# A change to a kernel

A Trainium2 kernel in raw Bass for eight cores. Each change is traced through the code before it is run; then its result is given, and at the end why.

## The inputs

From the reference program:

~~~python
kernel_name = 'mk_prb_d1_jaxref_1024_64761f'
def setup_inputs(seed: int = 0):
    np.random.seed(seed)
    _w = jnp.asarray
    def _L0_attn_setup():
        import jax, jax.numpy as jnp
        import numpy as np
        key = jax.random.key(seed)
        ks = jax.random.split(key, 5)
        B, T, D = (4, 4096, 1024)
        x = jax.random.normal(ks[0], (B, T, D), dtype=jnp.float32)
        Wqkv = jax.random.normal(ks[1], (D, 3 * D), dtype=jnp.float32) * D ** (-0.5)
        bqkv = jax.random.normal(ks[2], (3 * D,), dtype=jnp.float32) * 0.02
        Wout = jax.random.normal(ks[3], (D, D), dtype=jnp.float32) * D ** (-0.5)
        bout = jax.random.normal(ks[4], (D,), dtype=jnp.float32) * 0.02
        return {'x': x, 'Wqkv': Wqkv, 'bqkv': bqkv, 'Wout': Wout, 'bout': bout}
    _L0_attn_in = _L0_attn_setup()
    def _L0_ffn_setup():
        import jax, jax.numpy as jnp
        import numpy as np
        D_IN, D_HID = (1024, 4096)
        def _ternary(key, shape):
            return jax.random.randint(key, shape, -1, 2).astype(jnp.float32)
        def _tlin(x, w, s):
            return jnp.einsum('bsi,oi->bso', x, w) * s
        key = jax.random.key(seed)
        ks = jax.random.split(key, 12)
        inv = lambda fan: 1.0 / np.sqrt(fan).astype(np.float32)
        return {'x': jax.random.normal(ks[0], (4, 2048, D_IN), dtype=jnp.float32), 'w1_w': _ternary(ks[1], (D_HID, D_IN)), 'w1_s': jax.random.uniform(ks[2], (D_HID,), dtype=jnp.float32) * inv(D_IN), 'w2_w': _ternary(ks[3], (D_HID, D_IN)), 'w2_s': jax.random.uniform(ks[4], (D_HID,), dtype=jnp.float32) * inv(D_IN), 'h1_w': _ternary(ks[5], (D_HID, D_HID)), 'h1_s': jax.random.uniform(ks[6], (D_HID,), dtype=jnp.float32) * inv(D_HID), 'h2_w': _ternary(ks[7], (D_HID, D_HID)), 'h2_s': jax.random.uniform(ks[8], (D_HID,), dtype=jnp.float32) * inv(D_HID), 'w3_w': _ternary(ks[9], (D_IN, D_HID)), 'w3_s': jax.random.uniform(ks[10], (D_IN,), dtype=jnp.float32) * inv(D_HID)}
    _L0_ffn_in = _L0_ffn_setup()
    _d = {
        "L0_attn_x": _L0_attn_in["x"],
        "L0_attn_Wqkv": _L0_attn_in["Wqkv"],
        "L0_attn_bqkv": _L0_attn_in["bqkv"],
        "L0_attn_Wout": _L0_attn_in["Wout"],
        "L0_attn_bout": _L0_attn_in["bout"],
        "L0_ffn_w1_w": _L0_ffn_in["w1_w"],
        "L0_ffn_w1_s": _L0_ffn_in["w1_s"],
        "L0_ffn_w2_w": _L0_ffn_in["w2_w"],
        "L0_ffn_w2_s": _L0_ffn_in["w2_s"],
        "L0_ffn_h1_w": _L0_ffn_in["h1_w"],
        "L0_ffn_h1_s": _L0_ffn_in["h1_s"],
        "L0_ffn_h2_w": _L0_ffn_in["h2_w"],
        "L0_ffn_h2_s": _L0_ffn_in["h2_s"],
        "L0_ffn_w3_w": _L0_ffn_in["w3_w"],
        "L0_ffn_w3_s": _L0_ffn_in["w3_s"],
    }
    _x0 = _d["L0_attn_x"]
    _d["L0_attn_x"] = jax.random.normal(jax.random.fold_in(jax.random.key(seed), 1), (4, 4096, 1024), dtype=_x0.dtype)
    del _x0
    return _d
~~~

## The kernel

This version passes the check below. Parts that the changes do not touch are left out, as marked.

~~~python
import numpy as np
import ml_dtypes
import concourse.bass as bass
import concourse.mybir as mybir
from concourse.bass_utils import run_bass_kernel_spmd
from contextlib import ExitStack
F32 = mybir.dt.float32
BF16 = mybir.dt.bfloat16
F16 = mybir.dt.float16
AF = mybir.ActivationFunctionType
ALU = mybir.AluOpType
B, T, D, H = 4, 4096, 1024, 4096
NCORES = 8
TT = 1024
DC = D // 128
HC = H // 128
EPS = 1e-5
f32 = np.float32
TILES = [2, 3, 0, 1]
PIECES = [(0, 0, 512), (0, 512, 512), (1, 0, 1024), (2, 0, 1024), (3, 0, 1024)]
QP = (3, 4)
NORMS = [("k", 0), ("k", 1), ("k", 2), ("k", 3), ("q", 3), ("k", 4), ("q", 4)]
LAYER_GROUPS = [16, 16, 4]
LAYER_BASE = [0, 16, 32]
NG = 36
OPERAND = [
# ... lines 27 to 30 left out
RESULT = [{11: 7, 12: 8, 21: 9, 22: 10}, {11: 2, 12: 5, 21: 4, 22: 6}]
WO_FROM = 8
NR = 9
class Ring:
    def __init__(self):
        self.items = []
        self.at = {}
    def add(self, key):
        self.at[key] = len(self.items)
        self.items.append(key)
# ... lines 41 to 43 left out
        for kind in ("k", "q", "v"):
# ... lines 45 to 57 left out
def psum_order():
    place, before, last = {}, {}, {}
    def use(key, *banks):
        place[key] = banks
        before[key] = []
        for b in banks:
            if last.get(b) is not None and last[b] not in before[key]:
                before[key].append(last[b])
            last[b] = key
    def pair(n):
        return 2 * n, 2 * n + 1
    def stats(p):
        half = (p,) if p < 2 else (0, 1)
        use(("sum", p, 0), *[2 + h for h in half])
        use(("ssq", p, 0), *[4 + h for h in half])
    stats(0)
    for p, (_, lo, n) in enumerate(PIECES):
        half = (p,) if p < 2 else (0, 1)
        for oc in range(DC):
            if p < 2:
                use(("k", p, oc), (6, 7, 0, 1)[oc % 4])
            else:
                use(("k", p, oc), *pair((3, 0)[oc % 2]))
            if p < 4 and oc == (3 if p == 0 else 1):
                stats(p + 1)
        use(("kn", p, 0), *[4 + h for h in half])
        for oc in range(DC):
            if p in QP:
                use(("q", p, oc), *pair((3, 0, 1)[oc % 3]))
        if p in QP:
            use(("qn", p, 0), 2, 3)
        for oc in range(DC):
            if p < 2:
                use(("v", p, oc), (6, 7, 0, 1)[oc % 4])
            else:
                use(("v", p, oc), *pair((3, 0, 2 if p in QP else 1)[oc % 3]))
    for t in range(2):
        for n in range(HC):
            use(("w1", t, n), *pair((1, 2, 3, 0)[(2 * n) % 4]))
            use(("w2", t, n), *pair((1, 2, 3, 0)[(2 * n + 1) % 4]))
            if t == 0 and n % 2 and n // 2 >= WO_FROM:
                m = n - 1 - 2 * WO_FROM
                use(("wo", 0, m), *pair((1, 2, 3, 0)[m % 4]))
                use(("wo", 0, m + 1), *pair((1, 2, 3, 0)[(m + 1) % 4]))
        use(("st", t, 0), 0, 1)
        use(("st", t, 1), 2, 3)
    return place, before
def build_program():
    nc = bass.Bass("TRN2", target_bir_lowering=False, dynamic_dma_scratch_size=4096)
    x_hbm = nc.dram_tensor("x_fm", [D, T], F32, kind="ExternalInput").ap()
    wqkv = nc.dram_tensor("wqkv_t", [12, 128, 2048], F32, kind="ExternalInput").ap()
    wout = nc.dram_tensor("wout_t", [4, 128, 2048], F32, kind="ExternalInput").ap()
    w1 = nc.dram_tensor("w1_t", [16, 128, 2048], F32, kind="ExternalInput").ap()
    w2 = nc.dram_tensor("w2_t", [16, 128, 2048], F32, kind="ExternalInput").ap()
    h1 = nc.dram_tensor("h1_t", [64, 128, 2048], F32, kind="ExternalInput").ap()
    h2 = nc.dram_tensor("h2_t", [64, 128, 2048], F32, kind="ExternalInput").ap()
    w3 = nc.dram_tensor("w3_t", [16, 128, 2048], F32, kind="ExternalInput").ap()
    consts = nc.dram_tensor("consts", [128, 168], F32, kind="ExternalInput").ap()
    ones_h = nc.dram_tensor("ones_bf", [128, 128], BF16, kind="ExternalInput").ap()
    out_h = nc.dram_tensor("out_fm", [D, T // 2], F32, kind="ExternalOutput").ap()
    part_h = nc.dram_tensor("part_fm", [D, T // 2], F32).ap()
    xn1_h = nc.dram_tensor("xn1", [128, DC * TT], F16).ap()
    RING = ring_order()
    PLACE, BEFORE = psum_order()
    with ExitStack() as ctx:
        en = ctx.enter_context
        cst = en(nc.sbuf_tensor("cst", [128, 168], F32))
        ones_sb = en(nc.sbuf_tensor("ones_sb", [128, 128], BF16))
        kv_acc = en(nc.sbuf_tensor("kv_acc", [128, 8], F32))
        kvp = en(nc.sbuf_tensor("kvp", [128, 8], F32))
        blk = en(nc.sbuf_tensor("blk", [128, 11 * 8192], F16))
        ring = en(nc.sbuf_tensor("ring", [128, NR * 2048], F16))
        ta = en(nc.sbuf_tensor("ta", [128, 512], F32))
        tb = en(nc.sbuf_tensor("tb", [128, 512], F32))
        tu = en(nc.sbuf_tensor("tu", [128, 512], F32))
        ps = en(nc.psum_tensor("ps", [128, 4096], F32))
        BK, BV, BO, S1C, S2C, H1C, H2C, S3C = 8, 16, 24, 32, 64, 96, 128, 160
        def block(b, lo=0, n=8192):
            return blk[:, b * 8192 + lo:b * 8192 + lo + n]
        def chunk(b, c, n=1):
            return block(b, c * 512, n * 512)
        def f32_at(b, lo, n):
            return block(b, lo // 2, 2 * n).bitcast(F32)
        xs = [blk[:, j * 2048:(j + 1) * 2048].bitcast(F32) for j in range(10)]
        xb = [block(2, 4096 + j * 1024, 1024).bitcast(BF16) for j in range(2)]
# ... lines 143 to 155 left out
        xn_buf = [block(9), block(10)]
# ... lines 157 to 160 left out
        quads = blk[:, :].rearrange("p (b c t) -> p b c t", b=11, c=16)
        def rows(buf, c, n=TT):
            return buf[:, c * n:(c + 1) * n]
        def slot(pos, n=2048):
            return ring[:, (pos % NR) * 2048:(pos % NR) * 2048 + n]
        def area(key):
            banks = PLACE[key]
            return ps[:, banks[0] * 512:(banks[-1] + 1) * 512]
        def halves(key):
            return [ps[:, b * 512:(b + 1) * 512] for b in PLACE[key]]
        def seg(ap, p):
            _, lo, n = PIECES[p]
            return ap[:, lo:lo + n]
        def steps(ap, p):
            _, lo, n = PIECES[p]
            return [ap[:, c:c + 512] for c in range(lo, lo + n, 512)]
        def bank(k, G):
            n = {1: 0, 2: 0, 6: 1, 7: 1, 4: 1}.get(k, 2 + G % 2)
            return ps[:, n * 512:(n + 1) * 512]
        def sem(name):
            return en(nc.semaphore(name))
        s_ini, s_one = sem("s_ini"), sem("s_one")
        s_x = [sem(f"s_x{j}") for j in range(14)]
        s_w = [sem(f"s_w{j}") for j in range(NR)]
        s_xo = [sem(f"s_xo{j}") for j in range(4)]
        s_po = [sem(f"s_po{j}") for j in range(4)]
        s_save = sem("s_save")
        s_load = sem("s_load")
        s_pt = [sem(f"s_pt{j}") for j in range(8)]
        s_ot = [sem(f"s_ot{j}") for j in range(8)]
        s_sum, s_ssq, s_nrm, s_wo = sem("s_sum"), sem("s_ssq"), sem("s_nrm"), sem("s_wo")
        s_mm = {kind: sem("s_mm_" + kind) for kind in ("k", "q", "v", "w1", "w2")}
        s_P = {k: sem(f"s_P{k}") for k in range(1, 8)}
        s_take = {kind: sem("s_take_" + kind) for kind in ("k", "q", "v")}
        s_sqx, s_sqk = sem("s_sqx"), sem("s_sqk")
        s_u2, s_ln, s_rstd = sem("s_u2"), sem("s_ln"), sem("s_rstd")
        s_kln, s_rk, s_qln, s_rq = sem("s_kln"), sem("s_rk"), sem("s_qln"), sem("s_rq")
        s_sil, s_a = sem("s_sil"), sem("s_a")
        s_g = {q: sem(f"s_g{q}") for q in (11, 12, 21, 22)}
        s_set, s_xb, s_mean, s_var, s_ub = sem("s_set"), sem("s_xb"), sem("s_mean"), sem("s_var"), sem("s_ub")
        s_sqp, s_kp = sem("s_sqp"), sem("s_kp")
        s_na, s_xn, s_tp, s_tm, s_kv = sem("s_na"), sem("s_xn"), sem("s_tp"), sem("s_tm"), sem("s_kv")
        s_qs, s_qk, s_A, s_add = sem("s_qs"), sem("s_qk"), sem("s_A"), sem("s_add")
        s_S = {n: sem(f"s_S{n}") for n in range(1, 5)}
        s_T = {n: sem(f"s_T{n}") for n in range(1, 5)}
        s_b, s_u3, s_c22, s_c21, s_c12 = sem("s_b"), sem("s_u3"), sem("s_c22"), sem("s_c21"), sem("s_c12")
        s_y = {q: sem(f"s_y{q}") for q in (11, 12, 21, 22)}
        X_FILL = {}
        count = [0] * 10
        for p in range(5):
            for c in range(DC):
                if p < 2:
                    X_FILL[(p, c)] = (c - c % 2 if p else 10 + c // 2), 16
                    count[c] = 16 * (c % 2 == 0)
                else:
# ... lines 216 to 218 left out
        def x_slot(p, c):
            return xs[(PIECES[p][0] * DC + c) % 10]
        def x_landed(eng, p, c):
            j, value = X_FILL[(p, c)]
            eng.wait_ge(s_x[j], value)
            return seg(x_slot(p, c), p)
        def group_of(t, layer, j):
            return t * NG + LAYER_BASE[layer] + j
        def where(G):
            t, g = divmod(G, NG)
            layer = 0 if g < 16 else 1 if g < 32 else 2
            return t, layer, g - LAYER_BASE[layer]
        def result_count(G):
            t, layer, j = where(G)
            return t * 32 + LAYER_BASE[layer] + j + 1
        def y_count(G):
            t, layer, j = where(G)
            return t * 4 + j + 1
        def t_count(t, layer, q):
            return t * 12 + layer * 4 + q + 1
# ... lines 239 to 272 left out
        for pos, (kind, _, _) in enumerate(RING.items):
# ... lines 274 to 276 left out
        def landed(eng, key):
            pos = RING.at[key]
            eng.wait_ge(s_w[pos % NR], fills[pos])
            return slot(pos)
        def weight_source(kind, i, n):
            if kind in ("k", "q", "v"):
                return wqkv[{"q": 0, "k": 4, "v": 8}[kind] + n, :, :]
            if kind in ("w1", "w2", "wo"):
                return {"w1": w1, "w2": w2, "wo": wout}[kind][n, :, :]
            quarter = ("A11", "A21", "A22", "A12").index(kind)
            layer, j = where(n)[1:]
            return (h1, h2, w3)[layer][j * 4 + quarter, :, :]
        def pool_program(po):
            for pos, (kind, i, n) in enumerate(RING.items):
                if kind == "S1":
                    continue
                if pos == 0:
                    po.wait_ge(s_x[11], 16)
                if pos == 2:
                    po.wait_ge(s_x[4], 16)
                if pos >= NR:
                    po.wait_ge(*ring_done(pos - NR))
                    if RING.items[pos - NR][0] == "S1":
                        po.wait_ge(s_S[2], ring_done(pos - NR)[1])
                po.dma_start(out=slot(pos), in_=weight_source(kind, i, n)).then_inc(s_w[pos % NR], 16)
        def out_rows(j, q):
            return j + (4 if q in (21, 22) else 0)
        Y = [(t, j, q) for t in range(2) for j in range(4) for q in (11, 22, 21, 12)]
        Y_AT = {key: n for n, key in enumerate(Y)}
        def y_place(t, j, q):
            r, col = out_rows(j, q), t * TT + (512 if q in (12, 22) else 0)
            return slice(r * 128, (r + 1) * 128), slice(col, col + 512)
        def sp_program(sp):
            sp.dma_start(out=ones_sb[:, :], in_=ones_h).then_inc(s_one, 16)
            for p in range(2):
                if p == 1:
                    sp.dma_start(out=cst[:, :], in_=consts).then_inc(s_ini, 16)
                    sp.wait_ge(s_x[12], 16)
                t0 = TILES[0] * TT + p * 512
                for c in range(0, DC, 2):
                    sp.dma_start(out=blk[:, c * 2048:(c + 2) * 2048].bitcast(F32).rearrange("p (c t) -> p c t", c=2)
                                 [:, :, p * 512:(p + 1) * 512],
                                 in_=x_hbm[c * 128:(c + 2) * 128, t0:t0 + 512].rearrange("(c p) t -> p c t", c=2)
                                 ).then_inc(s_x[X_FILL[(p, c)][0]], 16)
            for p in range(2, 5):
                i = PIECES[p][0]
                for c in range(DC):
                    n = i * DC + c
                    if n >= 10:
                        sp.wait_ge(s_xn, n - 9 + DC)
                    sp.dma_start(out=xs[n % 10], in_=x_hbm[c * 128:(c + 1) * 128, TILES[i] * TT:(TILES[i] + 1) * TT]
                                 ).then_inc(s_x[n % 10], 16)
            sp.wait_ge(s_xn, 5 * DC)
            sp.dma_start(out=xn1_h, in_=xn_buf[1]).then_inc(s_save, 16)
            sp.wait_ge(s_save, 16)
            sp.wait_ge(s_mm["v"], 5 * DC)
            def load_x(n):
                t, c = divmod(n, DC)
                if n >= 4:
                    sp.wait_ge(s_po[n % 4], 16 * (n // 4))
                sp.dma_start(out=xo[n % 4], in_=x_hbm[c * 128:(c + 1) * 128, t * TT:(t + 1) * TT]
                             ).then_inc(s_xo[n % 4], 16)
            for n in range(3):
                load_x(n)
            for n in range(2 * DC):
                t, c = divmod(n, DC)
                sp.wait_ge(s_add, n + 1)
                sp.dma_start(out=part_h[c * 128:(c + 1) * 128, t * TT:(t + 1) * TT], in_=xo[n % 4]
                             ).then_inc(s_po[n % 4], 16)
                if n + 3 < 2 * DC:
                    load_x(n + 3)
            for j in range(4):
                sp.wait_ge(s_po[j], 64)
            def load_part(n):
                t, j, q = Y[n]
                r, col = y_place(t, j, q)
                sp.dma_start(out=pt[n % 8], in_=part_h[r, col]).then_inc(s_pt[n % 8], 16)
            for t in range(2):
                sp.wait_ge(s_P[7], group_of(t, 1, 15) + 1)
                if t == 0:
                    sp.wait_ge(s_P[2], group_of(0, 1, 15) + 1)
                    sp.dma_start(out=xn_buf[0], in_=xn1_h).then_inc(s_load, 16)
                for n in range(16 * t, 16 * t + 8):
                    load_part(n)
                for n in range(16 * t, 16 * t + 16):
                    _, j, q = Y[n]
                    r, col = y_place(t, j, q)
                    sp.wait_ge(s_y[q], t * 4 + j + 1)
                    sp.dma_start(out=out_h[r, col], in_=ot[n % 8]).then_inc(s_ot[n % 8], 16)
                    if n + 8 < 16 * t + 16:
                        load_part(n + 8)
            for j in range(8):
                sp.wait_ge(s_ot[j], 64)
        def pe_program(pe):
            def room(key):
                for old in BEFORE[key]:
                    if old[0] == "st":
                        products_taken(old)
                    else:
                        pe.wait_ge(*taken(old))
            def products_taken(key):
                last = group_of(key[1], 2, 3)
                if key[2] == 0:
                    pe.wait_ge(s_y[11], y_count(last))
                    pe.wait_ge(s_c21, last + 1)
                else:
                    pe.wait_ge(s_c12, last + 1)
            def stat_pair(p, j):
                J = p * 4 + j
                if j == 0:
                    room(("sum", p, 0))
                    room(("ssq", p, 0))
                pe.wait_ge(s_xb, J + 1)
                for out, src in zip(halves(("sum", p, 0)), steps(xb[J % 2], p)):
                    m = pe.matmul(out, ones_sb[:, :], src, start=(j == 0), stop=(j == 3))
                m.then_inc(s_sum, 1)
                pe.wait_ge(s_sqp, J + 1)
                for out, src in zip(halves(("ssq", p, 0)), steps(sq[J % 2], p)):
                    m = pe.matmul(out, ones_sb[:, :], src, start=(j == 0), stop=(j == 3))
                m.then_inc(s_ssq, 1)
            def norm_pair(kind, p, j):
                key = (kind + "n", p, 0)
                if j == 0:
                    room(key)
                J = NORMS.index((kind, p)) * 4 + j
                pe.wait_ge(s_kp, J + 1)
                for out, src in zip(halves(key), steps(kp[j], p)):
                    m = pe.matmul(out, ones_sb[:, :], src, start=(j == 0), stop=(j == 3))
                m.then_inc(s_nrm, 1)
            def out_tile(kind, p, oc):
                i = PIECES[p][0]
                w = landed(pe, (kind, i, oc // 2))
                room((kind, p, oc))
                for kc in range(DC):
                    if oc == 0 and kind == "k":
                        pe.wait_ge(s_xn, p * DC + kc + 1)
                    lo = kc * 256 + oc % 2 * 128
                    for out, src in zip(halves((kind, p, oc)), steps(rows(xn_buf[i % 2], kc), p)):
                        m = pe.matmul(out, w[:, lo:lo + 128], src, start=(kc == 0), stop=(kc == DC - 1))
                m.then_inc(s_mm[kind], 1)
            def first_tiles():
                for oc in range(4):
                    room(("k", 0, oc))
                w = [landed(pe, ("k", 0, oc // 2)) for oc in range(4)]
                for kc in range(DC):
                    if kc in (3, 5, 7):
                        stat_pair(1, kc // 2 - 1)
                    pe.wait_ge(s_xn, kc + 1)
                    for oc in range(4):
                        lo = kc * 256 + oc % 2 * 128
                        m = pe.matmul(halves(("k", 0, oc))[0], w[oc][:, lo:lo + 128],
                                      steps(rows(xn_buf[0], kc), 0)[0], start=(kc == 0), stop=(kc == DC - 1))
                        if kc == DC - 1:
                            m.then_inc(s_mm["k"], 1)
            def hidden1(t):
                xn = xn_buf[0]
                if t == 1:
                    pe.wait_ge(s_load, 16)
                for u in range(16):
                    a = landed(pe, ("w1", t, u))
                    b = landed(pe, ("w2", t, u))
                    for jo in range(2):
                        n = 2 * u + jo
                        for kind, w in (("w1", a), ("w2", b)):
                            p = halves((kind, t, n))
                            room((kind, t, n))
                            for kc in range(DC):
                                for h in range(2):
                                    m = pe.matmul(p[h], w[:, kc * 256 + jo * 128:kc * 256 + (jo + 1) * 128],
                                                  rows(xn, kc)[:, h * 512:(h + 1) * 512],
                                                  start=(kc == 0), stop=(kc == DC - 1))
                            m.then_inc(s_mm[kind], 1)
                    if t == 0 and u >= WO_FROM:
                        attention_out(*divmod(u - WO_FROM, 4))
            def attention_out(s, u):
                w = landed(pe, ("wo", s, u))
                for jo in range(2):
# ... lines 454 to 456 left out
                    for kc in range(DC):
                        if u == 0 and jo == 0:
                            pe.wait_ge(s_qk, s * DC + kc + 1)
                        for h in range(2):
                            m = pe.matmul(p[h], w[:, kc * 256 + jo * 128:kc * 256 + (jo + 1) * 128],
# ... lines 462 to 464 left out
            def product(k, G, w, first):
                t, layer, j = where(G)
                for kc in range(16):
                    if j == 0 and k in (1, 2, 3):
                        quad = {1: 11, 2: 21, 3: 22}[k]
                        if layer > 0:
                            pe.wait_ge(s_g[quad], t * 32 + LAYER_BASE[layer - 1] + kc + 1)
                        else:
                            pe.wait_ge(s_A, t * HC + 2 * kc + (1 if k == 1 else 2))
                    if j == 0 and k >= 4 and kc % 4 == 0:
                        pe.wait_ge(s_T[{4: 4, 5: 1, 6: 2, 7: 3}[k]], t_count(t, layer, kc // 4))
                    m = pe.matmul(bank(k, G), w[:, kc * 128:(kc + 1) * 128], chunk(OPERAND[layer][k], kc),
                                  start=(first and kc == 0), stop=(kc == 15),
                                  skip_group_check=not first)
                m.then_inc(s_P[k], 1)
            def finish(G):
                t, _, g = G // NG, 0, G % NG
                pe.wait_ge(s_u3, G + 1)
                product(4, G, slot(RING.at[("A22", t, g)]), False)
                pe.wait_ge(s_c22, G + 1)
                pe.wait_ge(s_S[4], G + 1)
                product(3, G, slot(RING.at[("A12", t, g)]), False)
# ... lines 487 to 510 left out
                product(2, G, landed(pe, ("A12", t, g)), False)
                pe.wait_ge(s_b, G + 1)
                pe.wait_ge(s_S[3], G + 1)
                product(7, G, slot(RING.at[("A21", t, g)]), False)
                if g == NG - 1:
                    finish(G)
            pe.wait_ge(s_one, 16)
            for j in range(4):
                stat_pair(0, j)
            first_tiles()
            stat_pair(1, 3)
            for oc in range(4, DC):
                out_tile("k", 0, oc)
            for oc in range(DC):
                out_tile("v", 0, oc)
                if oc >= 4:
                    norm_pair("k", 0, oc - 4)
            for p in range(1, 5):
                for oc in range(DC):
                    out_tile("k", p, oc)
                    if p < 4 and oc % 2:
                        stat_pair(p + 1, oc // 2)
                normed = "k"
                if p in QP:
                    for oc in range(DC):
                        out_tile("q", p, oc)
                        if oc < 4:
                            norm_pair("k", p, oc)
                    normed = "q"
                for oc in range(DC):
                    out_tile("v", p, oc)
                    if oc < 4:
                        norm_pair(normed, p, oc)
            for t in range(2):
                hidden1(t)
                for g in range(NG):
                    group(t * NG + g)
        def act_program(ac):
            def square_x(p, c):
                J = p * 4 + c // 2
                src = x_landed(ac, p, c)
                if c % 2 == 0 and J >= 2:
                    ac.wait_ge(s_ssq, J - 1)
                out = sq_odd[J % 2] if c % 2 else sq[J % 2]
                ac.activation(seg(out, p), src, AF.Square).then_inc(s_sqx, 1)
            def rstd(p):
                mean, r, u = seg(tmp_f, p), seg(rstd_b, p), seg(u_b, p)
                ac.wait_ge(s_mean, p + 1)
                ac.activation(u, mean, AF.Square).then_inc(s_u2, 1)
                ac.wait_ge(s_var, p + 1)
                ac.activation(r, r, AF.Ln, bias=f32(EPS)).then_inc(s_ln, 1)
                ac.wait_ge(s_ln, p + 1)
                ac.activation(r, r, AF.Exp, scale=f32(-0.5)).then_inc(s_rstd, 1)
            def take(kind, p, oc):
                i = PIECES[p][0]
                dst, bias0, value = {"k": (kbuf, BK, p * DC + oc + 1), "v": (vbuf, BV, p * DC + oc + 1),
                                     "q": (qbuf[i - 2], 0, (p - 3) * DC + oc + 1)}[kind]
                dst = seg(rows(dst, oc), p)
                if kind != "q" and i > 0:
                    ac.wait_ge(s_tp, (i - 1) * DC + oc + 1)
                ac.wait_ge(s_mm[kind], value)
                ac.activation(dst, area((kind, p, oc)), AF.Identity,
                              bias=cst[:, bias0 + oc:bias0 + oc + 1]).then_inc(s_take[kind], 1)
                if kind == "v":
                    return
                n, j = NORMS.index((kind, p)), oc // 2
                if oc % 2 == 0 and n > 0:
                    ac.wait_ge(s_nrm, n * 4 + j - 3)
                if oc % 2 and n * 4 + j > 0:
                    ac.wait_ge(s_kp, n * 4 + j)
                ac.wait_ge(s_take[kind], value)
                ac.activation(seg(kp_odd if oc % 2 else kp[j], p), dst, AF.Square).then_inc(s_sqk, 1)
            def inverse_norm(kind, p):
                dst, s_mid, s_out, value = {"k": (rstdn_b, s_kln, s_rk, p + 1),
                                            "q": (rq_b, s_qln, s_rq, p - 2)}[kind]
                dst = seg(dst, p)
                if kind == "k" and p > 1:
                    ac.wait_ge(s_kv, PIECES[p][0] * DC)
                if kind == "q" and p > 3:
                    ac.wait_ge(s_qs, DC)
                ac.wait_ge(s_nrm, NORMS.index((kind, p)) * 4 + 4)
                ac.activation(dst, area((kind + "n", p, 0)), AF.Ln).then_inc(s_mid, 1)
                ac.wait_ge(s_mid, value)
                ac.activation(dst, dst, AF.Exp, scale=f32(-0.5)).then_inc(s_out, 1)
            def gate(t):
                if t == 1:
                    ac.wait_ge(s_y[21], 4)
                    ac.wait_ge(s_y[12], 4)
                for n in range(HC):
                    v = t * HC + n
                    ac.wait_ge(s_mm["w1"], v + 1)
                    if n > 1:
                        ac.wait_ge(s_A, v - 1)
                    ac.activation(sil[n % 2], area(("w1", t, n)), AF.Silu,
                                  scale=cst[:, S1C + n:S1C + n + 1]).then_inc(s_sil, 1)
# ... lines 606 to 617 left out
            def rest(G):
                results(G, 22, tu[:, :], (s_c22, G + 1))
                results(G, 21, ta[:, :], (s_c21, G + 1))
            def group(G):
# ... lines 622 to 626 left out
                if g > 0:
                    if where(G - 1)[1] < 2:
                        ac.wait_ge(s_g[21], result_count(G - 1))
                    else:
                        ac.wait_ge(s_y[21], y_count(G - 1))
                else:
                    ac.wait_ge(s_A, (t + 1) * HC)
                ac.activation(ta[:, :], bank(1, G), AF.Identity).then_inc(s_a, 1)
                if g > 0:
                    results(G - 1, 12, tb[:, :], (s_c12, G))
                results(G, 11, bank(1, G), (s_P[2], G + 1))
            for c in range(DC):
                square_x(0, c)
            rstd(0)
            for c in range(DC):
                square_x(1, c)
            ac.wait_ge(s_ini, 16)
            for oc in range(DC):
                if oc == 3:
                    rstd(1)
                take("k", 0, oc)
            for oc in range(DC):
                take("v", 0, oc)
            inverse_norm("k", 0)
            for p in range(1, 5):
                for oc in range(DC):
                    take("k", p, oc)
                    if p < 4:
                        square_x(p + 1, oc)
                if p < 4:
                    rstd(p + 1)
                normed = "k"
                if p in QP:
                    for oc in range(DC):
                        take("q", p, oc)
                        if oc == 4:
                            inverse_norm("k", p)
                    normed = "q"
                for oc in range(DC):
                    take("v", p, oc)
                    if oc == 4:
                        inverse_norm(normed, p)
            for t in range(2):
                gate(t)
                for g in range(NG):
                    group(t * NG + g)
        def dve_program(ve):
            def stat_pair(p, j):
                J = p * 4 + j
                a = x_landed(ve, p, 2 * j)
                b = x_landed(ve, p, 2 * j + 1)
                if J >= 2:
                    ve.wait_ge(s_sum, J - 1)
                ve.tensor_tensor(seg(xb[J % 2], p), a, b, ALU.add).then_inc(s_xb, 1)
                ve.wait_ge(s_sqx, p * DC + 2 * j + 2)
                ve.tensor_tensor(seg(sq[J % 2], p), seg(sq[J % 2], p), seg(sq_odd[J % 2], p),
                                 ALU.add).then_inc(s_sqp, 1)
            def norm_pair(kind, p, j):
                n = NORMS.index((kind, p))
                ve.wait_ge(s_sqk, n * DC + 2 * j + 2)
                ve.tensor_tensor(seg(kp[j], p), seg(kp[j], p), seg(kp_odd, p), ALU.add).then_inc(s_kp, 1)
            def rstd(p):
                mean, r, u = seg(tmp_f, p), seg(rstd_b, p), seg(u_b, p)
                ve.wait_ge(s_sum, p * 4 + 4)
                if p:
                    ve.wait_ge(s_xn, p * DC)
                ve.tensor_scalar(mean, area(("sum", p, 0)), float(1.0 / D), None, ALU.mult).then_inc(s_mean, 1)
                ve.wait_ge(s_ssq, p * 4 + 4)
                ve.wait_ge(s_u2, p + 1)
                ve.scalar_tensor_tensor(r, area(("ssq", p, 0)), float(1.0 / D), u,
                                        ALU.mult, ALU.subtract).then_inc(s_var, 1)
                ve.wait_ge(s_rstd, p + 1)
                ve.tensor_mul(u, mean, r).then_inc(s_ub, 1)
                ve.wait_ge(s_ub, p + 1)
                if p >= 3:
                    ve.wait_ge(s_mm["v"], (p - 1) * DC)
            def normalise(p, c):
                k = p * DC + c
                a = seg(x_slot(p, c), p)
                ve.tensor_mul(a, a, seg(rstd_b, p)).then_inc(s_na, 1)
                ve.wait_ge(s_na, k + 1)
                ve.tensor_tensor(seg(rows(xn_buf[PIECES[p][0] % 2], c), p), a, seg(u_b, p),
                                 ALU.subtract).then_inc(s_xn, 1)
            def key_value(i, oc):
                j = i * DC + oc
                if oc == 0:
                    ve.wait_ge(s_rk, i + 2)
                ve.wait_ge(s_take["k"], j + 1 + DC)
                ve.wait_ge(s_take["v"], j + 1 + DC)
                if j:
                    ve.wait_ge(s_tm, j)
                ve.tensor_mul(prod, rows(kbuf, oc), rows(vbuf, oc)).then_inc(s_tp, 1)
                ve.wait_ge(s_tp, j + 1)
                ve.scalar_tensor_tensor(prod, prod, 1.0, rstdn_b, ALU.mult, ALU.mult,
                                        accum_out=kvp[:, oc:oc + 1]).then_inc(s_tm, 1)
                ve.wait_ge(s_tm, j + 1)
                ve.tensor_add(kv_acc[:, oc:oc + 1], kv_acc[:, oc:oc + 1], kvp[:, oc:oc + 1]).then_inc(s_kv, 1)
            def scale_by_norm(s):
                ve.wait_ge(s_rq, s + 1)
                for oc in range(DC):
                    ve.tensor_mul(rows(qbuf[s], oc), rows(qbuf[s], oc), rq_b).then_inc(s_qs, 1)
            def scale_by_kv():
                ve.wait_ge(s_kv, 4 * DC)
                ve.wait_ge(s_qs, 2 * DC)
                for s in range(2):
                    for oc in range(DC):
                        ve.tensor_scalar(rows(qbuf[s], oc), rows(qbuf[s], oc), kv_acc[:, oc:oc + 1], None,
                                         ALU.mult).then_inc(s_qk, 1)
            def t_sum(n, t, layer, q):
                o = OPERAND[layer]
                count = t_count(t, layer, q)
                if n == 1:
# ... lines 739 to 750 left out
            def gate(t):
                for n in range(HC):
                    v = t * HC + n
                    j, upper = divmod(n, 2)
                    ve.wait_ge(s_mm["w2"], v + 1)
                    ve.wait_ge(s_sil, v + 1)
                    o = OPERAND[0]
                    two = (o[2], o[3]) if upper else (o[1], o[5])
                    ve.scalar_tensor_tensor(quads[:, two[0]:two[1] + 1:two[1] - two[0], j, :],
                                            area(("w2", t, n)).rearrange("p (h t) -> p h t", h=2),
                                            cst[:, S2C + n:S2C + n + 1],
                                            sil[n % 2].rearrange("p (h t) -> p h t", h=2),
                                            ALU.mult, ALU.mult).then_inc(s_A, 1)
                    if t == 0 and upper and j < 8:
                        key_value(3, j)
                        if j == 7:
                            scale_by_kv()
                    sums = {8: 0, 9: 1, 11: 2, 15: 3} if t == 0 else {3: 0, 7: 1, 11: 2, 15: 3}
                    if upper and j in sums:
                        if t == 1 and j == 3:
                            for m in range(8):
                                ve.wait_ge(s_ot[m], 32)
                        ve.wait_ge(s_A, v + 1)
                        for m in range(1, 5):
                            t_sum(m, t, 0, sums[j])
                    if t == 0 and upper and j >= WO_FROM:
                        attention_out(2 * (j - WO_FROM))
            def attention_out(first):
                for n in range(first, first + 2):
                    ve.wait_ge(s_wo, n + 1)
                    ve.wait_ge(s_xo[n % 4], 16 * (n // 4 + 1))
                    c = n % DC
                    ve.scalar_tensor_tensor(xo[n % 4], area(("wo", 0, n)), cst[:, BO + c:BO + c + 1],
                                            xo[n % 4], ALU.add, ALU.add).then_inc(s_add, 1)
# ... lines 785 to 796 left out
            def rest_22(G):
                ve.wait_ge(s_P[7], G + 1)
                if G % NG > 0:
                    prev = G - 1
                    if where(prev)[1] < 2:
                        ve.wait_ge(s_g[22], result_count(prev))
                    else:
                        ve.wait_ge(s_y[22], y_count(prev))
                ve.tensor_tensor(tu[:, :], bank(7, G), ta[:, :], ALU.add).then_inc(s_u3, 1)
                ve.wait_ge(s_u3, G + 1)
                ve.tensor_tensor(tu[:, :], bank(5, G), tu[:, :], ALU.add).then_inc(s_c22, 1)
                output(G, 22, tu[:, :], (s_c22, G + 1))
            def rest_21_12(G):
                ve.wait_ge(s_P[4], G + 1)
                ve.tensor_tensor(ta[:, :], bank(4, G), ta[:, :], ALU.add).then_inc(s_c21, 1)
                output(G, 21, ta[:, :], (s_c21, G + 1))
                ve.wait_ge(s_P[3], G + 1)
                ve.tensor_tensor(tb[:, :], bank(3, G), tb[:, :], ALU.add).then_inc(s_c12, 1)
                output(G, 12, tb[:, :], (s_c12, G + 1))
            def group(G):
# ... lines 817 to 863 left out
                output(G, 11, bank(1, G), (s_P[2], G + 1))
                if j == 0 and layer > 0:
                    for q in range(2, 4):
                        t_sum(4, t, layer, q)
                if layer < 2 and j % 4 == 0 and j > 0:
                    ve.wait_ge(s_g[11], result_count(G - 1))
                    ve.wait_ge(s_g[12], result_count(G - 1))
                    t_sum(1, t, layer + 1, j // 4 - 1)
                if g == NG - 1:
                    rest_22(G)
                    rest_21_12(G)
            ve.memset(kv_acc[:, :], 0.0).then_inc(s_set, 1)
            ve.wait_ge(s_set, 1)
            for j in range(4):
                stat_pair(0, j)
            rstd(0)
            for c in range(DC):
                normalise(0, c)
                if c % 2:
                    stat_pair(1, c // 2)
            rstd(1)
            for c in range(DC):
                normalise(1, c)
                if c % 2:
                    norm_pair("k", 0, c // 2)
            for p in range(1, 5):
                for oc in range(DC):
                    if p > 1:
                        key_value(p - 2, oc)
                    if oc % 2:
                        if p < 4:
                            stat_pair(p + 1, oc // 2)
                        norm_pair("k", p, oc // 2)
                if p < 4:
                    rstd(p + 1)
                for c in range(DC):
                    if p < 4:
                        normalise(p + 1, c)
                    if p in QP and c % 2:
                        norm_pair("q", p, c // 2)
                if p in QP:
                    scale_by_norm(p - 3)
            ve.wait_ge(s_ini, 16)
# ... lines 907 to 917 left out
def _prep_shared(inp):
    a = {k: np.ascontiguousarray(np.asarray(v, dtype=np.float32)) for k, v in inp.items()}
    def in_out_tile(wT, n_uo):
        arr = wT.reshape(8, 128, n_uo, 256).transpose(2, 1, 0, 3)
        return np.ascontiguousarray(arr.reshape(n_uo, 128, 2048))
    def halves(w):
        return w.reshape(2, 16, 128, -1).transpose(1, 0, 2, 3).reshape(w.shape)
    def quarters(w):
        n = w.shape[0] // 256
        arr = w.reshape(2, n, 128, 2, 16, 128).transpose(1, 0, 3, 5, 4, 2)
        arr = arr.reshape(n, 4, 128, 2048)[:, [0, 2, 3, 1]]
        return np.ascontiguousarray(arr.reshape(n * 4, 128, 2048))
# ... lines 930 to 938 left out
    def by_half(s):
        return s.reshape(2, 16, 128).transpose(1, 0, 2).reshape(32, 128).T
# ... lines 941 to 951 left out
def _prep_x(x, core):
    b, h = core // 2, core % 2
    xt = np.asarray(x[b], dtype=np.float32).T
    own = xt[:, h * 2048:(h + 1) * 2048]
    other = xt[:, (1 - h) * 2048:(2 - h) * 2048]
    return np.ascontiguousarray(np.concatenate([own, other], axis=1))
# ... lines 958 to 974 left out
~~~

## The check

Each version is built for the chip and then run in the instruction-level simulator with its race detector on. The run must end, and the outputs must be finite and agree with the reference within bounds. A version can fail by a data race, a semaphore race, a deadlock, NaN or inf, wrong values, a read of memory that it has not written, or a refusal by the build. The simulator fills memory that was never written with NaN and refuses most reads of bytes that still belong to an earlier tile.

## Change 1, to the kernel above

~~~diff
--- before.py
+++ after.py
@@ -71,26 +71,32 @@
         use(("sum", p, 0), *[2 + h for h in half])
         use(("ssq", p, 0), *[4 + h for h in half])
     stats(0)
-    for p, (_, lo, n) in enumerate(PIECES):
-        half = (p,) if p < 2 else (0, 1)
+    for oc in range(DC):
+        use(("k", 0, oc), (6, 7, 0, 1)[oc % 4])
+        if oc == 4:
+            stats(1)
+    use(("kn", 0, 0), 4)
+    for oc in range(DC):
+        use(("k", 1, oc), (6, 7, 0, 1)[oc % 4])
+        if oc == 4:
+            stats(2)
+    for p in range(2):
         for oc in range(DC):
-            if p < 2:
-                use(("k", p, oc), (6, 7, 0, 1)[oc % 4])
-            else:
-                use(("k", p, oc), *pair((3, 0)[oc % 2]))
-            if p < 4 and oc == (3 if p == 0 else 1):
+            use(("v", p, oc), (6, 7, 0)[oc % 3])
+            if p == 0 and oc == 4:
+                use(("kn", 1, 0), 1)
+    for p in range(2, 5):
+        for oc in range(DC):
+            use(("k", p, oc), *pair((3, 0)[oc % 2]))
+            if p < 4 and oc == 2:
                 stats(p + 1)
-        use(("kn", p, 0), *[4 + h for h in half])
-        for oc in range(DC):
-            if p in QP:
-                use(("q", p, oc), *pair((3, 0, 1)[oc % 3]))
-        if p in QP:
-            use(("qn", p, 0), 2, 3)
-        for oc in range(DC):
-            if p < 2:
-                use(("v", p, oc), (6, 7, 0, 1)[oc % 4])
-            else:
-                use(("v", p, oc), *pair((3, 0, 2 if p in QP else 1)[oc % 3]))
+        for kind in "qv" if p in QP else "v":
+            for oc in range(DC):
+                use((kind, p, oc), *pair((3, 0, 2 if kind == "v" and p in QP else 1)[oc % 3]))
+                if oc == 2 and kind == ("q" if p in QP else "v"):
+                    use(("kn", p, 0), 4, 5)
+                if oc == 2 and kind == "v" and p in QP:
+                    use(("qn", p, 0), 2, 3)
     for t in range(2):
         for n in range(HC):
             use(("w1", t, n), *pair((1, 2, 3, 0)[(2 * n) % 4]))
@@ -124,7 +130,7 @@
         cst = en(nc.sbuf_tensor("cst", [128, 168], F32))
         ones_sb = en(nc.sbuf_tensor("ones_sb", [128, 128], BF16))
         kv_acc = en(nc.sbuf_tensor("kv_acc", [128, 8], F32))
-        kvp = en(nc.sbuf_tensor("kvp", [128, 8], F32))
+        kvp = en(nc.sbuf_tensor("kvp", [128, 32], F32))
         blk = en(nc.sbuf_tensor("blk", [128, 11 * 8192], F16))
         ring = en(nc.sbuf_tensor("ring", [128, NR * 2048], F16))
         ta = en(nc.sbuf_tensor("ta", [128, 512], F32))
@@ -197,7 +203,7 @@
         s_kln, s_rk, s_qln, s_rq = sem("s_kln"), sem("s_rk"), sem("s_qln"), sem("s_rq")
         s_sil, s_a = sem("s_sil"), sem("s_a")
         s_g = {q: sem(f"s_g{q}") for q in (11, 12, 21, 22)}
-        s_set, s_xb, s_mean, s_var, s_ub = sem("s_set"), sem("s_xb"), sem("s_mean"), sem("s_var"), sem("s_ub")
+        s_xb, s_mean, s_var, s_ub = sem("s_xb"), sem("s_mean"), sem("s_var"), sem("s_ub")
         s_sqp, s_kp = sem("s_sqp"), sem("s_kp")
         s_na, s_xn, s_tp, s_tm, s_kv = sem("s_na"), sem("s_xn"), sem("s_tp"), sem("s_tm"), sem("s_kv")
         s_qs, s_qk, s_A, s_add = sem("s_qs"), sem("s_qk"), sem("s_A"), sem("s_add")
@@ -311,7 +317,7 @@
             for p in range(2):
                 if p == 1:
                     sp.dma_start(out=cst[:, :], in_=consts).then_inc(s_ini, 16)
-                    sp.wait_ge(s_x[12], 16)
+                    sp.wait_ge(s_w[1], 16)
                 t0 = TILES[0] * TT + p * 512
                 for c in range(0, DC, 2):
                     sp.dma_start(out=blk[:, c * 2048:(c + 2) * 2048].bitcast(F32).rearrange("p (c t) -> p c t", c=2)
@@ -414,18 +420,18 @@
                     for out, src in zip(halves((kind, p, oc)), steps(rows(xn_buf[i % 2], kc), p)):
                         m = pe.matmul(out, w[:, lo:lo + 128], src, start=(kc == 0), stop=(kc == DC - 1))
                 m.then_inc(s_mm[kind], 1)
-            def first_tiles():
+            def first_tiles(p):
                 for oc in range(4):
-                    room(("k", 0, oc))
+                    room(("k", p, oc))
                 w = [landed(pe, ("k", 0, oc // 2)) for oc in range(4)]
                 for kc in range(DC):
-                    if kc in (3, 5, 7):
-                        stat_pair(1, kc // 2 - 1)
-                    pe.wait_ge(s_xn, kc + 1)
+                    if p == 1 and kc >= 4 and kc % 2 == 0:
+                        norm_pair("k", 0, kc // 2)
+                    pe.wait_ge(s_xn, p * DC + kc + 1)
                     for oc in range(4):
                         lo = kc * 256 + oc % 2 * 128
-                        m = pe.matmul(halves(("k", 0, oc))[0], w[oc][:, lo:lo + 128],
-                                      steps(rows(xn_buf[0], kc), 0)[0], start=(kc == 0), stop=(kc == DC - 1))
+                        m = pe.matmul(halves(("k", p, oc))[0], w[oc][:, lo:lo + 128],
+                                      steps(rows(xn_buf[0], kc), p)[0], start=(kc == 0), stop=(kc == DC - 1))
                         if kc == DC - 1:
                             m.then_inc(s_mm["k"], 1)
             def hidden1(t):
@@ -517,30 +523,44 @@
             pe.wait_ge(s_one, 16)
             for j in range(4):
                 stat_pair(0, j)
-            first_tiles()
-            stat_pair(1, 3)
+            first_tiles(0)
             for oc in range(4, DC):
                 out_tile("k", 0, oc)
-            for oc in range(DC):
-                out_tile("v", 0, oc)
-                if oc >= 4:
-                    norm_pair("k", 0, oc - 4)
-            for p in range(1, 5):
+                stat_pair(1, oc - 4)
+            norm_pair("k", 0, 0)
+            norm_pair("k", 0, 1)
+            first_tiles(1)
+            for oc in range(4, DC):
+                out_tile("k", 1, oc)
+                if oc % 2 == 0:
+                    stat_pair(2, oc // 2 - 2)
+            for p in range(2):
+                for oc in range(DC):
+                    out_tile("v", p, oc)
+                    if p == 0 and oc in (1, 3):
+                        stat_pair(2, oc // 2 + 2)
+                    if p == 0 and oc >= 4:
+                        norm_pair("k", 1, oc - 4)
+            for p in range(2, 5):
                 for oc in range(DC):
                     out_tile("k", p, oc)
-                    if p < 4 and oc % 2:
-                        stat_pair(p + 1, oc // 2)
+                    if p < 4 and oc in (2, 4, 6):
+                        stat_pair(p + 1, oc // 2 - 1)
                 normed = "k"
                 if p in QP:
                     for oc in range(DC):
                         out_tile("q", p, oc)
-                        if oc < 4:
-                            norm_pair("k", p, oc)
+                        if p < 4 and oc == 0:
+                            stat_pair(p + 1, 3)
+                        if 2 <= oc < 6:
+                            norm_pair("k", p, oc - 2)
                     normed = "q"
                 for oc in range(DC):
                     out_tile("v", p, oc)
-                    if oc < 4:
-                        norm_pair(normed, p, oc)
+                    if p not in QP and oc == 0:
+                        stat_pair(p + 1, 3)
+                    if 2 <= oc < 6:
+                        norm_pair(normed, p, oc - 2)
             for t in range(2):
                 hidden1(t)
                 for g in range(NG):
@@ -585,7 +605,7 @@
                                             "q": (rq_b, s_qln, s_rq, p - 2)}[kind]
                 dst = seg(dst, p)
                 if kind == "k" and p > 1:
-                    ac.wait_ge(s_kv, PIECES[p][0] * DC)
+                    ac.wait_ge(s_tm, PIECES[p][0] * DC)
                 if kind == "q" and p > 3:
                     ac.wait_ge(s_qs, DC)
                 ac.wait_ge(s_nrm, NORMS.index((kind, p)) * 4 + 4)
@@ -642,29 +662,39 @@
                 square_x(1, c)
             ac.wait_ge(s_ini, 16)
             for oc in range(DC):
-                if oc == 3:
+                if oc == 6:
                     rstd(1)
                 take("k", 0, oc)
+            inverse_norm("k", 0)
+            for oc in range(DC):
+                square_x(2, oc)
+                take("k", 1, oc)
             for oc in range(DC):
                 take("v", 0, oc)
-            inverse_norm("k", 0)
-            for p in range(1, 5):
+                if oc == 4:
+                    rstd(2)
+            inverse_norm("k", 1)
+            for oc in range(DC):
+                take("v", 1, oc)
+            for p in range(2, 5):
                 for oc in range(DC):
-                    take("k", p, oc)
                     if p < 4:
                         square_x(p + 1, oc)
-                if p < 4:
-                    rstd(p + 1)
+                    take("k", p, oc)
                 normed = "k"
                 if p in QP:
                     for oc in range(DC):
                         take("q", p, oc)
-                        if oc == 4:
+                        if p < 4 and oc == 0:
+                            rstd(p + 1)
+                        if oc == 6:
                             inverse_norm("k", p)
                     normed = "q"
                 for oc in range(DC):
                     take("v", p, oc)
-                    if oc == 4:
+                    if p not in QP and oc == 0:
+                        rstd(p + 1)
+                    if oc == 6:
                         inverse_norm(normed, p)
             for t in range(2):
                 gate(t)
@@ -718,15 +748,17 @@
                 ve.tensor_mul(prod, rows(kbuf, oc), rows(vbuf, oc)).then_inc(s_tp, 1)
                 ve.wait_ge(s_tp, j + 1)
                 ve.scalar_tensor_tensor(prod, prod, 1.0, rstdn_b, ALU.mult, ALU.mult,
-                                        accum_out=kvp[:, oc:oc + 1]).then_inc(s_tm, 1)
-                ve.wait_ge(s_tm, j + 1)
-                ve.tensor_add(kv_acc[:, oc:oc + 1], kv_acc[:, oc:oc + 1], kvp[:, oc:oc + 1]).then_inc(s_kv, 1)
+                                        accum_out=kvp[:, j:j + 1]).then_inc(s_tm, 1)
             def scale_by_norm(s):
                 ve.wait_ge(s_rq, s + 1)
                 for oc in range(DC):
                     ve.tensor_mul(rows(qbuf[s], oc), rows(qbuf[s], oc), rq_b).then_inc(s_qs, 1)
             def scale_by_kv():
-                ve.wait_ge(s_kv, 4 * DC)
+                ve.wait_ge(s_tm, 4 * DC)
+                ve.tensor_add(kvp[:, 0:16], kvp[:, 0:16], kvp[:, 16:32]).then_inc(s_kv, 1)
+                ve.wait_ge(s_kv, 1)
+                ve.tensor_add(kv_acc[:, :], kvp[:, 0:8], kvp[:, 8:16]).then_inc(s_kv, 1)
+                ve.wait_ge(s_kv, 2)
                 ve.wait_ge(s_qs, 2 * DC)
                 for s in range(2):
                     for oc in range(DC):
@@ -872,28 +904,34 @@
                 if g == NG - 1:
                     rest_22(G)
                     rest_21_12(G)
-            ve.memset(kv_acc[:, :], 0.0).then_inc(s_set, 1)
-            ve.wait_ge(s_set, 1)
             for j in range(4):
                 stat_pair(0, j)
             rstd(0)
             for c in range(DC):
                 normalise(0, c)
-                if c % 2:
-                    stat_pair(1, c // 2)
+            for j in range(4):
+                stat_pair(1, j)
+            norm_pair("k", 0, 0)
+            norm_pair("k", 0, 1)
             rstd(1)
             for c in range(DC):
                 normalise(1, c)
-                if c % 2:
-                    norm_pair("k", 0, c // 2)
-            for p in range(1, 5):
+                if c in (1, 2):
+                    norm_pair("k", 0, c + 1)
+            for j in range(4):
+                stat_pair(2, j)
+                norm_pair("k", 1, j)
+            rstd(2)
+            for c in range(DC):
+                normalise(2, c)
+            for p in range(2, 5):
                 for oc in range(DC):
-                    if p > 1:
-                        key_value(p - 2, oc)
-                    if oc % 2:
-                        if p < 4:
-                            stat_pair(p + 1, oc // 2)
-                        norm_pair("k", p, oc // 2)
+                    key_value(p - 2, oc)
+                    if oc % 2 == 0 and p < 4:
+                        stat_pair(p + 1, oc // 2)
+                    if oc in (3, 5, 7):
+                        norm_pair("k", p, oc // 2 - 1)
+                norm_pair("k", p, 3)
                 if p < 4:
                     rstd(p + 1)
                 for c in range(DC):
~~~

### Trace

1. Hunks in order.
- `psum_order`: new bank plan. k0 and k1 use banks 6,7,0,1; `stats(1)` and `stats(2)` come after oc 4; kn0 is in bank 4 and kn1 in bank 1; v0/v1 use 6,7,0; p 2..4 are reordered, with kn in 4,5 and qn in 2,3.
- `kvp`: [128,8] becomes [128,32]. `s_set` is dropped.
- SP: before the p=1 loads, the wait on `s_x[12]` becomes `s_w[1]` ≥ 16.
- PE: `first_tiles(p)` loses its stat pairs and gains norm pairs for p=1. The main sequence is reordered, so stat_pair(1,*) follows out_tile k0 oc 4..7.
- ACT: `inverse_norm` waits on `s_tm`. The order of takes, squares, rstd and inverse_norm changes after `square_x(1, c)`.
- DVE: `key_value` writes `kvp[:, j]`, and the sum moves to `scale_by_kv`. The memset is removed and the main sequence reordered.

2. Space. Bytes per partition: cst 672, ones 256, kv_acc 32, kvp 128, blk 180224, ring 36864, ta/tb/tu 6144. That sums to 224320, and the 4096 scratch makes 228416. The trn2 partition has 224 KiB, which is 229376, so at most 960 bytes remain.

3. Does `kvp` sum correctly? j = i*8+oc runs 0..31, and each column is written by its own `accum_out`. `scale_by_kv` waits `s_tm` ≥ 32, adds columns 0:16 and 16:32, waits `s_kv` ≥ 1, adds 0:8 and 8:16 into `kv_acc`, then waits `s_kv` ≥ 2. Every column is written before it is read and `kv_acc` is wholly written, so the removed memset is not needed. `prod` is guarded by `if j: ve.wait_ge(s_tm, j)` before its next write.

4. `inverse_norm` for k: p=2 waits `s_tm` ≥ 8, p=3 ≥ 16, p=4 ≥ 24. The reader of `rstdn_b` is the instruction that increments `s_tm`, so the overwrite is ordered after it.

5. Can SP's wait on `s_w[1]` close a loop with Pool? Pool's pos 0 waits `s_x[11]`, filled by SP's p=0 loads before this wait. Pos 1 has no wait of its own, so `s_w[1]` reaches 16. Pos 2 waits `s_x[4]`, filled by SP after its wait. No cycle forms. The next fill of that slot, pos 10, lies behind `ring_done(1)`, whose body is left out.

6. Start of the PE stream. `wait_ge(s_one, 16)`, then stat_pair(0, 0..3): `s_sum` and `s_ssq` reach 4. For these DVE needs `s_sqx` 2, 4, 6, 8. ACT's square_x(0,4) has J=2 and waits `s_ssq` ≥ 1, and square_x(0,6) waits ≥ 2. PE's pairs 0 and 1 have no other obstacle, so this part runs.

7. `first_tiles(0)`. Room for k0 oc 0..3 in banks 6, 7, 0, 1: nothing used those banks before, so BEFORE is empty. Weights at chunks 0 and 1 land. `s_xn` 1..8 comes from DVE `normalise(0, c)` after rstd(0), which ACT issues right after square_x(0,*). PE finishes with `s_mm["k"]` = 4. `s_ssq` is still 4, because the stat_pair(1, 0..2) calls inside this function are gone.

8. Next on PE: `for oc in range(4, DC): out_tile("k", 0, oc)` and then `stat_pair(1, oc - 4)`. For oc=4, `room(("k", 0, 4))` runs before the matmuls. Its bank is (6,7,0,1)[4%4] = 6, and bank 6 was last used by ("k",0,0), so BEFORE is [("k",0,0)]. PE executes `pe.wait_ge(*taken(old))` for that key. The body of `taken` is left out. The only instruction printed that reads that bank's k0 tile is ACT's `take("k", 0, 0)`, which increments `s_take["k"]` to 1.

9. When does ACT reach `take("k", 0, 0)`? Its stream is square_x(0, 0..7), rstd(0), square_x(1, 0..7), `ac.wait_ge(s_ini, 16)`, then take k0. The diff leaves the `square_x(1, c)` loop before the takes. By hand for p=1:
- c=0: J=4, wait `s_ssq` ≥ 3, met (4).
- c=1: no `s_ssq` wait.
- c=2: J=5, wait ≥ 4, met.
- c=3: no `s_ssq` wait.
- c=4: J=6, wait `s_ssq` ≥ 5.

10. Who provides the fifth `s_ssq`? Only PE's `stat_pair` increments it: four for p=0, and the fifth is stat_pair(1,0). That call now stands after out_tile("k",0,4). So ACT at square_x(1,4) waits for PE's stat_pair(1,0), PE stands before it in room(("k",0,4)) waiting for the take of k0 oc 0, and that take stands behind square_x(1,4) in ACT's stream. The waits are in each engine's program order, so neither can pass. The cycle depends on no timing.

11. Could a different engine break it? DVE at that point is in stat_pair(1, 2): J=6, `ve.wait_ge(s_sum, J - 1)` = 5, also supplied by PE's stat_pair(1,0). DVE is stuck too and frees no bank. In the earlier text stat_pair(1,0) was issued at kc=3 of `first_tiles`, before any room wait on k0 takes, so the square loop could finish. That escape is removed.

12. Remaining places, briefly. PE's p=2..4 order agrees with the bank plan: q3 oc 2 takes banks 2,3 after sum4, kn3 takes 4,5 after ssq4, v3 oc 2 follows kn3, and qn3 follows q3 oc 5. `xn_buf[0]` is rewritten for p=3 behind `s_mm["v"]` ≥ 16, which covers v1. No earlier fault shows there, and the stop in step 10 comes before any of it.

13. Weighing. Before the stop only the p=0 statistics, the first normalisation and the first k tiles run, and those are ordered. The fault in steps 8 to 10 is met on every schedule. The one unseen line, `taken`, would have to let PE reuse bank 6 with its reader not yet run, which is implausible for the guard of that bank. The forecast is a deadlock among PE, ACT and DVE near the start, with ACT waiting for `s_ssq` ≥ 5.

Verdict before the run: it deadlocks (chance of passing: 2 in 100).

### Result

The version deadlocked.

~~~text
DeadlockException: Deadlock detected!
simulate(): machine quiescent with 5 timeline(s) still parked — deadlock:
  Core 0: ACT waits for PE, PE waits for ACT.
  Core 0: ACT is stuck at I-17052 (EventSemaphore, just before kernel.py:575): s_ssq (Sem152) is 4 and must be >= 5. PE I-355 (Matmult, kernel.py:401) would add 1, but comes 12 instructions after I-343, where PE is stuck; 15 more instructions would add to it.
  Core 0: PE is stuck at I-343 (EventSemaphore, just before kernel.py:421): s_take_k (Sem167) is 0 and must be >= 1. ACT I-17063 (Activation, kernel.py:592) would add 1, but comes 11 instructions after I-17052, where ACT is stuck; 39 more instructions would add to it.
  Core 0: PL is stuck at I-18516 (EventSemaphore, just before kernel.py:307): s_mm_k (Sem155) is 4 and must be >= 10. PE I-351 (Matmult, kernel.py:421) would add 1, but comes 8 instructions after I-343, where PE is stuck; 35 more instructions would add to it.
  Core 0: SP is stuck at I-59 (EventSemaphore, just before kernel.py:333): s_xn (Sem192) is 8 and must be >= 9. DVE I-14000 (TensorTensor, kernel.py:738) would add 1, but comes 25 instructions after I-13975, where DVE is stuck; 31 more instructions would add to it.
  Core 0: DVE is stuck at I-13975 (EventSemaphore, just before kernel.py:710): s_sum (Sem151) is 4 and must be >= 5. PE I-353 (Matmult, kernel.py:397) would add 1, but comes 10 instructions after I-343, where PE is stuck; 15 more instructions would add to it.
~~~

## Trying a fix

Step 10 found it: s_ssq 4, needed 5, against s_take_k 0, needed 1. Pairs (1,0) and (1,1) must precede k0 tile 4, since square_x(1,6) needs 6. Likewise take("q",3,0) needs s_nrm 13, whose norm_pair likely awaits s_var 5, hence s_u2 from the later rstd(4).

~~~diff
--- before.py
+++ after.py
@@ -525,7 +525,10 @@
                 stat_pair(0, j)
             first_tiles(0)
+            stat_pair(1, 0)
+            stat_pair(1, 1)
             for oc in range(4, DC):
                 out_tile("k", 0, oc)
-                stat_pair(1, oc - 4)
+                if oc > 5:
+                    stat_pair(1, oc - 4)
             norm_pair("k", 0, 0)
             norm_pair("k", 0, 1)
@@ -685,7 +688,7 @@
                 if p in QP:
                     for oc in range(DC):
-                        take("q", p, oc)
                         if p < 4 and oc == 0:
                             rstd(p + 1)
+                        take("q", p, oc)
                         if oc == 6:
                             inverse_norm("k", p)
~~~

Banks 3 and 5 have no earlier user, so pairs (1,0) and (1,1) need no take, and s_ssq 6 releases all the squares. ACT's rstd(4) needs only s_mean 5 and s_var 5; PE reaches stat_pair(4,3) after q3 tile 0, whose bank waits for k3 tile 6 alone. Counts and space stay as they are. The main risk is a left-out body, taken or a buffer placement, that clashes with the reordered streams. Chance of passing: 87 in 100.

The patched version passed the check.

The run confirms that both edits together complete, though not on a chip; the `rstd` move rests on a guess at left-out `taken` and was not tested alone. The patch cures the cycle and gives up two interleavings of pairs with tiles. "needs only s_mean 5 and s_var 5" is false: `rstd(4)` also waits for its own `s_ln`. `psum_order` still lists `stats(1)` after tile 4, harmlessly, and could move.

## Why change 1 failed

Each engine passes its waits in program order, so a statistic that ACT needs before a take may not stand on PE behind the tile that waits for that take; the code and the message show it. In the passing kernel, `first_tiles` issued pairs 0 to 2 and pair 3 followed it, all before any wait on a take. A chip would hang too, because every instruction that would still add to either semaphore stands behind the two parked waits.

The second cycle is likely and never showed in a run. Its rule is the same: on ACT, a take whose square needs a norm pair may not precede the `rstd` whose `s_u2` DVE awaits before the PSUM read that frees that norm pair's banks. The kernel before the change ran `rstd(p + 1)` ahead of the q takes.

The trace in hindsight. The forecast of the trace was right. Steps 8 to 10 decided it and hold, and step 11's account of DVE matches the message as well. Step 8 rested on the left-out body of `taken`; the message settles it for k0 tile 4. The word "only" in step 13 is false: ACT's `square_x(1, 0)` to `square_x(1, 3)` and DVE's `stat_pair(1, 0)` and `stat_pair(1, 1)` also ran before the stop, which does not change the verdict. Step 12 compared PE's order with the bank plan but not with ACT's, and so missed the likely second cycle through `s_nrm` and `rstd(4)`. The patched version does not have it, but its passing does not prove that the cycle was there. On step 5's question about `ring_done(1)`, PL was parked as a victim of PE, and the patched version ran to its end.

To carry over. When matmuls that feed statistics are moved behind tiles that reuse PSUM banks, walk each consumer engine's stream to see whether the bank's release stands behind a wait on those same statistics. Repeat the walk for every moved `rstd` or norm call.
